# A change to a kernel

A Trainium2 kernel in Tile. Each change is traced through the code before it is run; then its result is given, and at the end why.

## The inputs

From the reference program:

~~~python
kernel_name = 'mk_adaln_d2_jaxref_r8_197e6f'
~~~

The reference program's inputs, by name, type and shape:

~~~text
L0_attn_x: float32 [16, 256, 128]
L0_attn_Wqkv: float32 [128, 384]
L0_attn_bqkv: float32 [384]
L0_attn_Wout: float32 [128, 128]
L0_attn_bout: float32 [128]
L0_attn_rel_emb: float32 [511, 8]
L0_ffn_router_w: float32 [128, 16]
L0_ffn_router_b: float32 [16]
L0_ffn_gate_up_proj: float32 [16, 128, 256]
L0_ffn_gate_up_bias: float32 [16, 256]
L0_ffn_down_proj: float32 [16, 128, 128]
L0_ffn_down_bias: float32 [16, 128]
L0_c: float32 [16, 128]
L0_wmod: float32 [128, 768]
L1_attn_Wk: float32 [128, 1024]
L1_attn_Wv: float32 [128, 1024]
L1_attn_Wo: float32 [1024, 128]
L1_attn_gate: float32 [16, 2]
L1_attn_freqs: float32 [16, 64]
L1_ffn_W_r: float32 [128, 128]
L1_ffn_W_k: float32 [128, 128]
L1_ffn_W_v: float32 [128, 128]
L1_ffn_mu_r: float32 [128]
L1_ffn_mu_k: float32 [128]
L1_c: float32 [16, 128]
L1_wmod: float32 [128, 768]
~~~

## The kernel

This version passes the check below. Parts that the changes do not touch are left out, as marked.

~~~python
import math
import struct
from contextlib import ExitStack
import concourse.bass as bass
import concourse.tile as tile
from concourse import mybir
from concourse.bass import ts
from concourse.masks import make_identity
from concourse._compat import with_exitstack
F32 = mybir.dt.float32
AF = mybir.ActivationFunctionType
ALU = mybir.AluOpType
AX = mybir.AxisListType
ENG = mybir.EngineType
IN_ORDER = {ENG.PE, ENG.DVE, ENG.Activation, ENG.Pool}
P = 128
B, T, D = 16, 256, 128
NIT = T // P
NCH = B // 2
EPS = 1e-5
NH, DH = 16, 8
NU, NS = 2, 2
NR = NU * NS
ONES = 16
QSCALE = 1.0 / math.sqrt(DH)
ROUTED = (2, 7)
NE, TOPK = 16, 4
ALPHA, LIMIT = 1.702, 7.0
GONE = -3.0e38
HD = 1024
NJ = HD // P
PHASE = 10.0
ROUND = 12582912.0
TWO_PI = 2.0 * math.pi
TWO_PI_IN = 6.283185
PI_IN = 3.1415925
TWO_PI_HI = 6.28125
TWO_PI_LO = TWO_PI - TWO_PI_HI
@with_exitstack
def tile_adaln_two_layers(ctx: ExitStack, tc: tile.TileContext, a: dict, out: bass.AP):
    nc = tc.nc
    const = ctx.enter_context(tc.tile_pool(name="const", bufs=1))
    small = ctx.enter_context(tc.tile_pool(name="small", bufs=4))
    def load(name, shape, src):
        t = const.tile(shape, F32, tag=name, name=name)
        nc.sync.dma_start(t, src)
        return t
    ident = const.tile([P, P], F32, tag="ident", name="ident")
    make_identity(nc, ident)
    neg_half4 = const.tile([P, 4], F32, tag="neg_half4", name="neg_half4")
    nc.gpsimd.memset(neg_half4, -0.5)
    neg_half = neg_half4[:, 0:NIT]
    neg_one = const.tile([P, 4], F32, tag="neg_one", name="neg_one")
    nc.gpsimd.memset(neg_one, -1.0)
    half_pi = const.tile([P, 1], F32, tag="half_pi", name="half_pi")
    ramp = const.tile([P, NE], F32, tag="ramp", name="ramp")
    inv_sqrt_t = const.tile([P, NIT], F32, tag="inv_sqrt_t", name="inv_sqrt_t")
    def later_constants():
        nc.gpsimd.memset(half_pi, math.pi / 2)
        nc.gpsimd.iota(ramp, [[-1, NE]], base=NE, channel_multiplier=0, allow_small_or_imprecise_dtypes=True)
        nc.gpsimd.iota(inv_sqrt_t, [[P, NIT]], base=1, channel_multiplier=1, allow_small_or_imprecise_dtypes=True)
        nc.gpsimd.tensor_tensor(inv_sqrt_t, inv_sqrt_t, neg_half, ALU.pow)
    setup_pool = tc.tile_pool(name="setup", bufs=1, side="right")
    setup = setup_pool.__enter__()
    cT0 = setup.tile([P, B], F32, tag="cT0", name="cT0")
    nc.sync.dma_start(cT0, a["c0T"])
    wmod0 = setup.tile([P, 6 * D], F32, tag="wmod0", name="wmod0")
    nc.sync.dma_start(wmod0, a["wmod0"])
    x = []
    for b in range(B):
        t = const.tile([P, NIT, D], F32, tag=f"x{b}", name=f"x{b}")
        x.append(t)
    def load_x(b, queue=nc.sync):
        queue.dma_start(x[b], a["x"][b].rearrange("(i p) d -> p i d", p=P))
# ... lines 75 to 91 left out
    gates = const.tile([P, NJ, 2], F32, tag="gates", name="gates")
# ... lines 93 to 100 left out
    def gated(dst, src, pool, tag):
        shape = list(dst.shape)
        sign = pool.tile(shape, F32, tag=f"{tag}_sign", name=f"{tag}_sign")
        nc.vector.tensor_scalar(sign, src, 0.0, 2.0, ALU.is_ge, ALU.mult)
        size = pool.tile(shape, F32, tag=f"{tag}_size", name=f"{tag}_size")
        nc.vector.scalar_tensor_tensor(size, sign, 1.0, src, ALU.subtract, ALU.mult)
        nc.vector.tensor_scalar(size, size, 0.25, None, ALU.max)
        nc.vector.scalar_tensor_tensor(dst, sign, 1.0, size, ALU.subtract, ALU.mult)
    mod = [const.tile([P, 6, B], F32, tag=f"mod{n}", name=f"mod{n}") for n in range(2)]
    gbT0, gaT1, gbT1 = (const.tile([P, B], F32, tag=nm, name=nm) for nm in ("gbT0", "gaT1", "gbT1"))
    def silu(n, c, pool):
        half = pool.tile([P, B], F32, tag=f"silu_half{n}", name=f"silu_half{n}")
        nc.vector.tensor_scalar(half, c, 0.5, None, ALU.mult)
        sc = pool.tile([P, B], F32, tag=f"silu{n}", name=f"silu{n}")
        nc.scalar.activation(sc, c, AF.Tanh, scale=0.5)
        nc.vector.scalar_tensor_tensor(sc, sc, 1.0, half, ALU.add, ALU.mult)
        return sc
    def modulation(n, wmod, sc, ks, psum):
        pm = psum.tile([P, len(ks), B], F32, tag="m", name=f"pmod{n}_{ks[0]}")
        for i, k in enumerate(ks):
            nc.tensor.matmul(pm[:, i, :], wmod[:, ts(k, D)], sc, start=True, stop=True)
        nc.vector.tensor_copy(mod[n][:, ks[0] : ks[-1] + 1, :], pm)
        for k in (1, 4):
            if k in ks:
                nc.vector.tensor_scalar(mod[n][:, k, :], mod[n][:, k, :], 1.0, None, ALU.add)
    def figures(c, tag):
        stats = small.tile([P, 4, nc.vector.BN_STATS_DIM], F32, tag="stats", name=f"stats_{tag}_{c}")
        mv = small.tile([P, 4, nc.vector.BN_AGGR_DIM], F32, tag="mv", name=f"mv_{tag}_{c}")
        for i in range(4):
            nc.vector.bn_stats(stats[:, i, :], x[2 * c + i // 2][:, i % 2, :])
            nc.vector.bn_aggr(mv[:, i, :], stats[:, i, :])
        return mv
    def normalizer(c, mv, pool, tag):
        rstd = pool.tile([P, 4], F32, tag=f"rstd_{tag}", name=f"rstd_{tag}_{c}")
        nc.gpsimd.tensor_scalar(rstd, mv[:, :, 1], EPS, None, ALU.add)
        nc.gpsimd.tensor_tensor(rstd, rstd, neg_half4, ALU.pow)
        off = pool.tile([P, 4], F32, tag=f"mean_{tag}", name=f"mean_{tag}_{c}")
        nc.gpsimd.tensor_tensor(off, mv[:, :, 0], neg_one, ALU.mult)
        nc.gpsimd.tensor_tensor(off, off, rstd, ALU.mult)
        return rstd, off
    def normed(c, scale_off, pool, tag, place="hn3"):
        rstd, off = scale_off
        hn = pool.tile([P, 4, D], F32, tag=place, name=f"hn_{tag}_{c}")
        for i in range(4):
            nc.scalar.activation(
                hn[:, i, :],
                x[2 * c + i // 2][:, i % 2, :],
                AF.Identity,
                bias=off[:, i : i + 1],
                scale=rstd[:, i : i + 1],
            )
        return hn
    def turned(c, hn, psum, tag):
        pt = psum.tile([P, 4, P], F32, tag="m", name=f"pln_{tag}_{c}")
        for i in range(4):
            nc.tensor.transpose(pt[:, i, :], hn[:, i, :], ident)
        return pt
    def modulated(c, pt, shift, scale, dsts):
        for k in range(2):
            b = 2 * c + k
            nc.scalar.activation(
                dsts[k],
                pt[:, 2 * k : 2 * k + 2, :].rearrange("p i t -> p (i t)"),
                AF.Identity,
                bias=mod[1][:, shift, b : b + 1],
                scale=mod[1][:, scale, b : b + 1],
            )
    with ExitStack() as moe_scope:
        moe_in = moe_scope.enter_context(tc.tile_pool(name="moe_in", bufs=1))
        hT2 = [moe_in.tile([P, 2, T], F32, tag=f"hT2_{c}", name=f"hT2_{c}") for c in range(NCH)]
        def load_moe(name, shape, src):
            t = moe_in.tile(shape, F32, tag=name, name=name)
            nc.sync.dma_start(t, src)
            return t
        w_gu = load_moe("w_gu", [P, NE, 2 * D], a["gate_up"].rearrange("e h f -> h e f"))
        b_gu = load_moe("b_gu", [P, 2, NE], a["gate_up_b"])
        w_dn = load_moe("w_dn", [P, NE, D], a["down"].rearrange("e i h -> i e h"))
        b_dn = load_moe("b_dn", [NE, D], a["down_b"])
        logits = moe_in.tile([P, 4 * NCH, NE], F32, tag="logits", name="logits")
        scores_of = moe_in.tile([P, 4 * NCH, NE], F32, tag="scores", name="scores")
        score = [scores_of[:, 4 * c : 4 * c + 4, :] for c in range(NCH)]
        logit = [logits[:, 4 * c : 4 * c + 4, :] for c in range(NCH)]
        def route(c, rt):
            m = 4 * (c - ROUTED[ROUTED.index(c) - 1] if c != ROUTED[0] else c + 1)
            lg = logits[:, 4 * c + 4 - m : 4 * c + 4, :]
            shape = [P, m, NE]
            def tl(nm):
                return rt.tile([P, m, NE], F32, tag=f"rt_{nm}", name=f"rt_{nm}_{c}")
            def tl1(nm, k=0):
                return rt.tile([P, m], F32, tag=f"rt_{nm}", name=f"rt_{nm}_{c}_{k}")
            def wide(t):
                return t.unsqueeze(2).to_broadcast(shape)
            left, top = lg, None
            for k in range(TOPK):
                yield "late"
                most = tl1(f"most{min(k, 1)}", k)
                nc.vector.tensor_reduce(most, left, AX.X, ALU.max)
                top = top if k else most
                at = tl("at")
                nc.vector.tensor_tensor(at, left, wide(most), ALU.is_equal)
                nc.vector.tensor_tensor(at, at, ramp.unsqueeze(1).to_broadcast(shape), ALU.mult)
                yield "late"
                first = tl1("first", k)
                nc.vector.tensor_reduce(first, at, AX.X, ALU.max)
                nc.vector.tensor_tensor(at, at, wide(first), ALU.is_equal)
                yield "late"
                rest = tl("left")
                nc.vector.scalar_tensor_tensor(rest, at, GONE, left, ALU.mult, ALU.add)
                left = rest
            yield "late"
            chosen = tl("chosen")
            nc.vector.tensor_tensor(chosen, left, lg, ALU.not_equal)
            e = tl("exp")
            nc.vector.tensor_tensor(e, lg, wide(top), ALU.subtract)
            nc.scalar.activation(e, e, AF.Exp)
            nc.vector.tensor_tensor(e, e, chosen, ALU.mult)
            yield "late"
            total = tl1("total")
            nc.vector.tensor_reduce(total, e, AX.X, ALU.add)
            nc.vector.reciprocal(total, total)
            nc.vector.tensor_tensor(scores_of[:, 4 * c + 4 - m : 4 * c + 4, :], e, wide(total), ALU.mult)
        cross = moe_scope.enter_context(tc.tile_pool(name="cross", bufs=2))
        wide_pool = moe_scope.enter_context(tc.tile_pool(name="wide", bufs=3))
        dram = moe_scope.enter_context(tc.tile_pool(name="moe_dram", bufs=2, space=bass.MemoryType.DRAM))
        SOME = 4
        scTs, rows_, wide = {}, {}, {}
        def spread_scores(c, psum):
            psc = psum.tile([NE, 4, P], F32, tag="m", name=f"psc_{c}")
            for i in range(4):
                nc.tensor.transpose(psc[:, i, :], score[c][:, i, :], ident)
            scTs[c] = cross.tile([NE, 2 * T], F32, tag="scT", name=f"scT_{c}")
            nc.scalar.activation(scTs[c], psc.rearrange("e i t -> e (i t)"), AF.Copy, scale=1.0 / ALPHA)
            rows_[c] = dram.tile([NE, 2 * T], F32, tag="rows", name=f"scores_{c}")
            nc.sync.dma_start(rows_[c], scTs[c])
        def widened(q):
            c, h = divmod(q, NE // SOME)
            wide[q] = wide_pool.tile([P, SOME, 2 * T], F32, tag="wide", name=f"wide_{q}")
            nc.sync.dma_start(wide[q], rows_[c][h * SOME : (h + 1) * SOME, :].partition_broadcast(P))
        with ExitStack() as scope:
            ap = scope.enter_context(tc.tile_pool(name="attn", bufs=2))
            ap1 = scope.enter_context(tc.tile_pool(name="attn1", bufs=1))
            rt = scope.enter_context(tc.tile_pool(name="route", bufs=2))
            p_m = scope.enter_context(tc.tile_pool(name="pa_m", bufs=8, space=bass.MemoryType.PSUM))
            scope.enter_context(tc.manual_schedule(engines=IN_ORDER))
            home = {"psum": p_m}
            def bank(shape, nm):
                return home["psum"].tile(shape, F32, tag="m", name=nm)
            v_aug = [ap1.tile([P, 4, NH, 32], F32, tag=f"v_aug{i}", name=f"v_aug{i}") for i in range(2)]
            maxima = [ap1.tile([P, NIT, P], F32, tag=f"maxima{i}", name=f"maxima{i}") for i in range(3)]
            SOON = B - 4
            ga = {
                some: [
                    pool.tile([P, 4 if some else SOON, D], F32, tag=f"{nm}{some}", name=f"{nm}{some}", bufs=1)
# ... lines 254 to 257 left out
            def gate_row(b, i):
                some = SOON if b >= SOON else 0
                return ga[some][i][:, b - some : b - some + 1, :].to_broadcast([P, NIT, D])
            def filled(i):
                nc.gpsimd.memset(v_aug[i], 0.0)
                nc.gpsimd.memset(v_aug[i][:, :, :, DH : DH + 1], 1.0)
            sc0 = silu(0, cT0, setup)
            def rest_of_setup():
# ... lines 266 to 268 left out
                rows = setup.tile([B, D], F32, tag="rows", name="rows")
                gated(rows, pg, setup, "rows")
                there = dram.tile([B, D], F32, tag="ga_rows", name="ga_rows", bufs=1)
# ... lines 272 to 276 left out
                bias = ap1.tile([P, D], F32, tag="bias", name="bias")
# ... lines 278 to 307 left out
            def row_maxima(n, s):
                mx = maxima[n % 3]
                for g in range(4):
                    nc.vector.tensor_reduce(mx[:, :, 32 * g + ONES], s[g], AX.X, ALU.max, negate=True)
                return mx
            def with_maxima(n, mx):
                b, r = rounds[n]
                c, k = divmod(b, 2)
                pm = bank([P, NIT, P], f"pmx_{n}")
                for i in range(NIT):
                    nc.tensor.transpose(pm[:, i, :], mx[:, i, :], ident)
                q2 = ap.tile([P, T], F32, tag="q2", name=f"q2_{n}")
                nc.vector.tensor_tensor(q2, qs[c][:, r, k, :], pm.rearrange("p i t -> p (i t)"), ALU.add)
                return q2
            def weights(n, q2):
                b, r = rounds[n]
                c, k = divmod(b, 2)
                e = ap.tile([P, 4, NIT, T], F32, tag="exp", name=f"exp_{n}")
# ... lines 326 to 339 left out
            def values(n, e):
# ... lines 341 to 355 left out
                if r == 0:
                    outs[b] = cross.tile([P, NU, T], F32, tag="o", name=f"o_{b}")
# ... lines 358 to 360 left out
                else:
                    upper = ap.tile([P, T], F32, tag="upper", name=f"upper_{n}")
                    nc.scalar.copy(upper, po)
                    nc.gpsimd.tensor_tensor(o, o, upper, ALU.add)
            def normalized(c, tag):
                stats = small.tile([P, 4, nc.vector.BN_STATS_DIM], F32, tag="stats", name=f"stats_{tag}_{c}")
                mv = small.tile([P, 4, nc.vector.BN_AGGR_DIM], F32, tag="mv", name=f"mv_{tag}_{c}")
                rstd = small.tile([P, 4], F32, tag="rstd", name=f"rstd_{tag}_{c}")
                hn = cross.tile([P, 4, D], F32, tag="hn4", name=f"hn_{tag}_{c}")
# ... lines 370 to 400 left out
            def project(c):
# ... lines 402 to 411 left out
                hT = ap.tile([P, 2, T], F32, tag="hT", name=f"hT_{c}")
                h2 = hT.rearrange("p k t -> p (k t)")
                scaled(c, hn, 0, 1, hT, "a0")
                qx = ap.tile([P, NR, 2, T], F32, tag="qx", name=f"qx_{c}")
                kx = ap.tile([P, NU, 2, T], F32, tag="kx", name=f"kx_{c}")
# ... lines 417 to 443 left out
            def attn_end(b):
# ... lines 445 to 452 left out
                inv = small.tile([P, NIT, NH], F32, tag="inv", name=f"inv_{b}")
                nc.vector.reciprocal(inv, heads_[:, :, :, DH])
                on = cross.tile([P, NIT, NH, DH], F32, tag="heads", name=f"heads_{b}")
# ... lines 456 to 462 left out
                oT = cross.tile([P, NIT, P], F32, tag="oT", name=f"oT_{b}")
# ... lines 464 to 470 left out
                y = cross.tile([P, NIT, D], F32, tag="y", name=f"y_{b}")
# ... lines 472 to 474 left out
            def routed(c):
                pl = bank([P, 4, NE], f"pl_{c}")
                h2 = hT2[c].rearrange("p k t -> p (k t)")
                for i in range(4):
                    nc.tensor.matmul(pl[:, i, :], h2[:, ts(i, P)], wr, start=True, stop=True)
                return pl
            def with_bias(c, pl):
                nc.vector.tensor_tensor(logit[c], pl, br_bc.unsqueeze(1).to_broadcast([P, 4, NE]), ALU.add)
# ... lines 483 to 496 left out
            def start(steps, rank=1):
                tasks.append([next(steps), steps, rank])
                tasks.sort(key=lambda t: t[2])
            def take_step(place, all_of_them=False):
                for t in list(tasks):
                    if t[0] == place:
                        t[0] = next(t[1], None)
                        if t[0] is None:
                            tasks.remove(t)
                        if not all_of_them:
                            return
            start(project(0), rank=0)
            take_step("dve")
# ... lines 510 to 515 left out
            def first_scores(c):
                yield "mid"
                spread_scores(c, p_m)
                if c == 0:
                    widened(0)
                    widened(1)
            q2s, es = {}, {}
            for n in range(len(rounds) + 2):
                if n < len(rounds):
# ... lines 525 to 530 left out
                    mx = row_maxima(n, s)
                else:
                    take_step("dve")
                if 1 <= n <= len(rounds):
                    es[n - 1] = weights(n - 1, q2s.pop(n - 1))
                if n >= 3 and rounds[n - 3][1] == NR - 1:
                    b = rounds[n - 3][0]
                    start(chunk_end(b // 2) if b % 2 else attn_end(b))
                if n >= 2:
                    values(n - 2, es.pop(n - 2))
                take_step("mid")
                take_step("end")
# ... lines 543 to 545 left out
                take_step("after", True)
                take_step("late")
            take_step("take", True)
        setup_pool.__exit__(None, None, None)
        late = ctx.enter_context(tc.tile_pool(name="late", bufs=1, side="right"))
        lp = ctx.enter_context(tc.tile_pool(name="norm1", bufs=2, side="right"))
        fp = ctx.enter_context(tc.tile_pool(name="figures1", bufs=NCH, side="right"))
        def load_late(name, shape, src):
            t = late.tile(shape, F32, tag=name, name=name)
            nc.sync.dma_start(t, src)
            return t
        w_k1 = load_late("w_k1", [P, HD], a["Wk"])
        w_v1 = load_late("w_v1", [P, HD], a["Wv"])
        w_assoc = load_late("w_assoc", [P, NJ, D], a["Wo"].rearrange("(j p) f -> p j f", p=P))
        with ExitStack() as scope:
            mp = scope.enter_context(tc.tile_pool(name="moe", bufs=2))
            mp3 = scope.enter_context(tc.tile_pool(name="moe3", bufs=3))
            behind = scope.enter_context(tc.tile_pool(name="behind", bufs=2))
            p_g, p_u, p_acc, p_m = (
                scope.enter_context(tc.tile_pool(name=nm, bufs=n, space=bass.MemoryType.PSUM))
                for nm, n in (("pe_g", 3), ("pe_u", 2), ("pe_acc", 2), ("pe_m", 1))
            )
            scope.enter_context(tc.manual_schedule(engines=IN_ORDER))
            N = 2 * T
            accs, work = {}, {}
            def gate_up(n):
                c, e = divmod(n, NE)
                h2 = hT2[c].rearrange("p k t -> p (k t)")
                pg = p_g.tile([P, N], F32, tag="g", name=f"pg_{n}")
                nc.tensor.matmul(pg, w_gu[:, e, 0 : 2 * D : 2], h2, start=True, stop=True)
                pu = p_u.tile([P, N], F32, tag="u", name=f"pup_{n}")
                nc.tensor.matmul(pu, w_gu[:, e, 1 : 2 * D : 2], h2, start=True, stop=True)
                g = mp3.tile([P, N], F32, tag="g", name=f"g_{n}")
                nc.vector.tensor_scalar(g, pg, b_gu[:, 0, e : e + 1], LIMIT, ALU.add, ALU.min)
                u = mp3.tile([P, N], F32, tag="u", name=f"u_{n}", bufs=4)
# ... lines 581 to 584 left out
            def act(n):
                c, e = divmod(n, NE)
                pg, u = work.pop(n)
                nc.vector.scalar_tensor_tensor(u, u, 1.0, pg, ALU.add, ALU.mult)
                nc.gpsimd.tensor_tensor(u, u, wide[n // SOME][:, n % SOME, :], ALU.mult)
                work[n] = u
            def down(n):
                c, e = divmod(n, NE)
                if e == 0:
                    accs[c] = p_acc.tile([P, N], F32, tag="acc", name=f"acc_{c}")
                    nc.tensor.matmul(accs[c], b_dn, scTs[c], start=True, stop=False)
                nc.tensor.matmul(accs[c], w_dn[:, e, :], work.pop(n), start=False, stop=(e == NE - 1))
            def chunk_end1(c):
                acc = accs.pop(c)
                pool, tag = (mp, "o") if c < NCH - 1 else (lp, "hn3")
                o = pool.tile([P, 2, T], F32, tag=tag, name=f"o_{c}")
                for k in range(2):
                    b = 2 * c + k
                    nc.scalar.activation(o[:, k, :], acc[:, ts(k, T)], AF.Identity, scale=gbT0[:, b : b + 1])
                return o
            def into_stream(c, o):
                pt = p_m.tile([P, 2, NIT, D], F32, tag="m", name=f"pmo_{c}")
                for k in range(2):
                    for i in range(NIT):
                        nc.tensor.transpose(pt[:, k, i, :], o[:, k, ts(i, P)], ident)
                for k in range(2):
                    b = 2 * c + k
                    nc.vector.tensor_tensor(x[b], pt[:, k], x[b], ALU.add)
            times = late.tile([P, T], F32, tag="v_first1", name="times")
            nc.gpsimd.iota(times, [[1, T]], base=0, channel_multiplier=0, allow_small_or_imprecise_dtypes=True)
            def prepare():
                cT1 = mp.tile([P, B], F32, tag="cT1", name="cT1", bufs=1)
                nc.sync.dma_start(cT1, a["c1T"])
                wmod1 = late.tile([P, 6 * D], F32, tag="phasor1", name="wmod1")
                nc.sync.dma_start(wmod1, a["wmod1"])
                yield
                yield
                sc1 = silu(1, cT1, behind)
                yield
                modulation(1, wmod1, sc1, tuple(range(6)), p_m)
                yield
                gated(gaT1, mod[1][:, 2, :], behind, "ga1")
                yield
                gated(gbT1, mod[1][:, 5, :], behind, "gb1")
                nc.vector.tensor_scalar(gbT1, gbT1, 0.5, None, ALU.mult)
                yield
                for p in range(NJ // 2):
                    theta = mp.tile([P, 2, T], F32, tag="theta", name=f"theta{p}", bufs=1)
# ... lines 633 to 635 left out
                    turns = mp.tile([P, 2, T], F32, tag="turns", name=f"turns{p}", bufs=1)
# ... lines 637 to 640 left out
                    for part in (TWO_PI_HI, TWO_PI_LO):
                        nc.vector.scalar_tensor_tensor(theta, turns, -part, theta, ALU.mult, ALU.add)
                        yield
                    nc.vector.tensor_scalar(rotor[:, 2 * p : 2 * p + 2, 1, :], theta, PI_IN, -PI_IN, ALU.min, ALU.max)
                    yield
                for j in range(NJ):
                    for w, i in ((w_pos, 0), (w_assoc, 1)):
                        nc.scalar.activation(w[:, j, :], w_assoc[:, j, :], AF.Copy, scale=gates[:, j, i : i + 1])
# ... lines 649 to 658 left out
                    yield
                tokens(0)
                yield
                pt = turned(0, hns.pop(0), p_m, "a1")
                yield
                into_tokens(0, pt)
                for j in range(2):
                    yield
                    turn_rotor(j)
                yield from first_steps()
            def first_steps():
                flat = hTs[0].rearrange("p k t -> p (k t)")
                for n in range(2):
                    another(late)
                    yield
                    pv = p_m.tile([P, 2, T], F32, tag="m", name=f"pv1_{n}")
                    nc.tensor.matmul(pv, w_v1[:, ts(n, P)], flat, start=True, stop=True)
                    v = late.tile([P, 2, T], F32, tag=f"v_first{n}", name=f"v_{n}")
                    nc.scalar.copy(v, pv)
                    firsts[n] = {"v": v}
                    yield
                    pk = p_m.tile([P, 2, T], F32, tag="m", name=f"pk1_{n}")
                    nc.tensor.matmul(pk, w_k1[:, ts(n, P)], flat, start=True, stop=True)
                    whole = mp.tile([P, 2, T], F32, tag="turns", name=f"whole_{n}", bufs=1)
                    nc.scalar.activation(whole, pk, AF.Copy, bias=ROUND)
                    off = whole
                    nc.vector.scalar_tensor_tensor(off, whole, ROUND, pk, ALU.subtract, ALU.subtract)
                    cs = phasor[n]
                    yield
                    nc.scalar.activation(cs[:, 1, :, 1:], off, AF.Sin, scale=-TWO_PI_IN)
                    yield
                    nc.scalar.activation(off, off, AF.Abs)
                    yield
                    nc.scalar.activation(cs[:, 0, :, 1:], off, AF.Sin, bias=half_pi, scale=-TWO_PI_IN)
                w = firsts[0]
                v2 = w["v"].unsqueeze(1).to_broadcast(both)
                bind = rotor[:, 0, :, :].unsqueeze(2).to_broadcast(both)
                w["pos"] = late.tile(both, F32, tag="bound_first", name="bound_pos_0")
                for s in range(2):
                    yield
                    nc.gpsimd.tensor_tensor(w["pos"][:, s], v2[:, s], bind[:, s], ALU.mult)
            hTs, figs, hns = {}, {}, {}
            def tokens(c):
                hns[c] = normed(c, figs.pop(c), lp, "a1")
            def into_tokens(c, pt):
                hTs[c] = lp.tile([P, 2, T], F32, tag="hT3", name=f"hT3_{c}")
                modulated(c, pt, 0, 1, [hTs[c][:, k, :] for k in range(2)])
            def turn_rotor(j):
                cos, sin = rotor[:, j, 0, :], rotor[:, j, 1, :]
                nc.scalar.activation(cos, sin, AF.Abs)
                nc.scalar.activation(cos, cos, AF.Sin, bias=half_pi, scale=-1.0)
                nc.scalar.activation(sin, sin, AF.Sin)
            both = [P, 2, 2, T]
            firsts = {}
            phasor = []
            def another(pool):
                i = len(phasor)
                phasor.append(pool.tile([P, 2, 2, T + 1], F32, tag=f"phasor{i}", name=f"phasor{i}"))
                nc.gpsimd.memset(phasor[i][:, :, :, 0:1], 0.0)
            rotor = late.tile([P, NJ, 2, T], F32, tag="rotor", name="rotor")
            w_pos = late.tile([P, NJ, D], F32, tag="w_pos", name="w_pos")
            rest_r, rest_k = (late.tile([P, 1], F32, tag=f"rest_{n}", name=f"rest_{n}") for n in "rk")
            wr_before, wk_before = (late.tile([P, D], F32, tag=f"w{n}_before", name=f"w{n}_before") for n in "rk")
            ready = prepare()
            home.update(psum=p_m)
            def last_end():
                c = NCH - 1
                for place in attn_end(2 * c + 1):
                    yield
                    if place != "end":
                        yield
                mv = figures(c, "f0")
                yield
                f = normalizer(c, mv, small, "f0")
                yield
                yield
# ... lines 735 to 741 left out
                with_bias(c, pl)
                yield from route(c, behind)
            tasks.append([None, last_end(), 1])
            def go_on():
                for t in tasks[:1]:
                    try:
                        next(t[1])
                    except StopIteration:
                        tasks.remove(t)
            total = NCH * NE
            for n in range(total + 4):
                if n < total:
                    gate_up(n)
                if 1 <= n <= total:
# ... lines 756 to 767 left out
                if e == 7 and 1 <= c < NCH - 1:
                    spread_scores(c + 1, p_m)
                if n % SOME == 0 and n + 2 * SOME < total:
                    widened(n // SOME + 2)
                if n >= 1:
                    go_on()
                if n > 2 * NE:
                    next(ready, None)
                if n == total:
                    assert next(ready, None) is None
    with ExitStack() as scope:
        hp = scope.enter_context(tc.tile_pool(name="holo", bufs=2))
        hp1 = scope.enter_context(tc.tile_pool(name="holo1", bufs=1))
        p_mem, p_keep, ps_m, p_out, p_x = (
            scope.enter_context(tc.tile_pool(name=nm, bufs=n, space=bass.MemoryType.PSUM))
            for nm, n in (("ph_mem", 1), ("ph_keep", 1), ("ph_m", 2), ("ph_out", 1), ("ph_x", 2))
        )
        scope.enter_context(tc.manual_schedule(engines=IN_ORDER))
        two_ones = struct.unpack("<f", struct.pack("<I", 0x3F803F80))[0]
        keep_words = p_keep.tile([P, 4, T // 2], F32, tag="keep", name="keep")
# ... lines 788 to 790 left out
        another(hp1)
        pos, work = {}, firsts
        steps = [(c, j) for c in range(NCH) for j in range(NJ)]
        def projected(n):
            c, j = steps[n]
            hT = hTs[c].rearrange("p k t -> p (k t)")
            pk = ps_m.tile([P, 2 * T], F32, tag="m", name=f"pk1_{n}")
            pv = ps_m.tile([P, 2 * T], F32, tag="m", name=f"pv1_{n}")
            whole = hp.tile([P, 2 * T], F32, tag="whole", name=f"whole_{n}")
            v = hp.tile([P, 2, T], F32, tag="v", name=f"v_{n}")
            def keys():
                nc.tensor.matmul(pk, w_k1[:, ts(j, P)], hT, start=True, stop=True)
                nc.scalar.activation(whole, pk, AF.Copy, bias=ROUND)
            def values():
                nc.tensor.matmul(pv, w_v1[:, ts(j, P)], hT, start=True, stop=True)
                nc.scalar.copy(v.rearrange("p k t -> p (k t)"), pv)
# ... lines 807 to 809 left out
        def phases(n):
            w = work[n]
            off = hp.tile([P, 2, T], F32, tag="off", name=f"off_{n}")
            flat = off.rearrange("p k t -> p (k t)")
            nc.vector.scalar_tensor_tensor(flat, w["whole"], ROUND, w["pk"], ALU.subtract, ALU.subtract)
            cs = phasor[n % 3]
            nc.scalar.activation(cs[:, 1, :, 1:], off, AF.Sin, scale=-TWO_PI_IN)
            nc.scalar.activation(off, off, AF.Abs)
            nc.scalar.activation(cs[:, 0, :, 1:], off, AF.Sin, bias=half_pi, scale=-TWO_PI_IN)
        def rot(n):
            return rotor[:, steps[n][1], :, :].unsqueeze(2).to_broadcast(both)
        def binders(n):
            w = work[n]
            v2 = w["v"].unsqueeze(1).to_broadcast(both)
            for nm, bind in (("pos", rot(n)), ("assoc", phasor[n % 3][:, :, :, 0:T])):
                if nm not in w:
                    w[nm] = hp.tile(both, F32, tag=f"bound_{nm}", name=f"bound_{nm}_{n}")
                    nc.gpsimd.tensor_tensor(w[nm], v2, bind, ALU.mult)
        def summed(n, nm, dst):
            nc.vector.tensor_tensor_scan(
                dst.rearrange("p s k t -> p (s k t)"),
                keep.rearrange("p s t -> p (s t)"),
                work[n][nm].rearrange("p s k t -> p (s k t)"),
                0.0,
                ALU.mult,
                ALU.add,
            )
        def out_project(n, i, w, m):
            c, j = steps[n]
            if c not in pos:
                pos[c] = p_out.tile([P, 2 * T], F32, tag="out", name=f"pout_{c}")
            for k in range(2):
                nc.tensor.matmul(
                    pos[c],
                    w[:, j, :],
                    m[:, k, :, :].rearrange("p k t -> p (k t)"),
                    start=(j == 0 and i == 0 and k == 0),
                    stop=(j == NJ - 1 and i == (n < len(steps) - 1) and k == 1),
                )
        def gated_out(c):
            po = pos.pop(c)
            o = hp.tile([P, 2, T], F32, tag="oT3", name=f"oT3_{c}")
            for k in range(2):
                b = 2 * c + k
                nc.scalar.activation(o[:, k, :], po[:, ts(k, T)], AF.Identity, scale=gaT1[:, b : b + 1])
            return o
        def with_tokens_first(c, o, nm, home=None):
            pool, tag = home or (p_x, "m")
            pt = pool.tile([P, 2, NIT, D], F32, tag=tag, name=f"{nm}_{c}")
            for k in range(2):
                for i in range(NIT):
                    nc.tensor.transpose(pt[:, k, i, :], o[:, k, ts(i, P)], ident)
            return pt
        def into_stream(b, pt):
            for i in range(NIT):
                nc.vector.scalar_tensor_tensor(
                    x[b][:, i, :], pt[:, i, :], inv_sqrt_t[:, i : i + 1], x[b][:, i, :], ALU.mult, ALU.add
                )
        shifted = []
        for i in range(2):
            t = hp1.tile([P, 2, T + 1], F32, tag=f"shifted{i}", name=f"shifted{i}")
            nc.gpsimd.memset(t[:, :, 0:1], 0.0)
            shifted.append(t)
        mix = {}
        def mixed(c, w_now, w_before, nm, p=None):
            hz = shifted[c % 2]
            if p is None:
                p = p_x.tile([P, 2, T], F32, tag="m", name=f"{nm}_{c}")
            nc.tensor.matmul(p, w_now, hz[:, :, 1:], start=True, stop=False)
            nc.tensor.matmul(p, w_before, hz[:, :, 0:T], start=False, stop=True)
            mix[c] = p
        def mix_means(c):
            total, less = (hp.tile([P, 4], F32, tag=f"{nm}_f1", name=f"{nm}_f1_{c}") for nm in ("total", "less"))
            unused = hp.tile([P, D], F32, tag="unused", name=f"unused_{c}", bufs=1)
            for i in range(4):
                nc.scalar.activation(unused, x[2 * c + i // 2][:, i % 2, :], AF.Copy, accum_out=total[:, i : i + 1])
            nc.scalar.activation(less, total, AF.Copy, scale=-1.0 / D)
            mix[c] = unused, less
        def mix_figures(c):
            unused, less = mix[c]
            off = hp.tile([P, 4], F32, tag="off_f1", name=f"off_f1_{c}")
            for i in range(4):
                nc.scalar.activation(
                    unused,
                    x[2 * c + i // 2][:, i % 2, :],
                    AF.Square,
                    bias=less[:, i : i + 1],
                    accum_out=off[:, i : i + 1],
                )
            mix[c] = less, off
        def mix_spread(c):
            less, off = mix[c]
            rstd = hp.tile([P, 4], F32, tag="rstd_f1", name=f"rstd_f1_{c}")
            nc.gpsimd.tensor_scalar(rstd, off, 1.0 / D, EPS, ALU.mult, ALU.add)
            nc.gpsimd.tensor_tensor(rstd, rstd, neg_half4, ALU.pow)
            nc.gpsimd.tensor_tensor(less, less, rstd, ALU.mult)
            mix[c] = rstd, less
        def mix_norm(c):
            mix[c] = normed(c, mix[c], hp, "f1", "hn_f1")
        def mix_tokens(c):
            hz = shifted[c % 2]
            modulated(c, mix[c], 3, 4, [hz[:, k, 1:] for k in range(2)])
        def mix_squares(c):
            ka = hp.tile([P, 2, T], F32, tag="ka", name=f"ka_{c}")
            nc.scalar.activation(ka, mix[c], AF.Relu)
            nc.scalar.activation(ka, ka, AF.Square)
            mix[c, "ka"] = ka
        def mix_sigmoid(c):
            r = hp.tile([P, 2, T], F32, tag="r", name=f"r_{c}")
            nc.scalar.activation(r, mix[c], AF.Tanh, scale=0.5)
            for k in range(2):
                half = gbT1[:, 2 * c + k : 2 * c + k + 1]
                nc.scalar.activation(r[:, k, :], r[:, k, :], AF.Identity, bias=half, scale=half)
            mix[c, "r"] = r
        def mix_values(c, pv=None):
            if pv is None:
                pv = p_x.tile([P, 2, T], F32, tag="m", name=f"pv2_{c}")
            nc.tensor.matmul(pv, w_v, mix.pop((c, "ka")), start=True, stop=True)
            mix[c] = pv
        def mix_gated(c, k):
            pv, r = mix[c], mix[c, "r"]
            nc.vector.tensor_tensor(r[:, k, :], pv[:, k, :], r[:, k, :], ALU.mult)
        def mix_out(b, pt):
            nc.vector.tensor_tensor(x[b], pt, x[b], ALU.add)
            nc.sync.dma_start(out[b].rearrange("(i p) d -> p i d", p=P), x[b])
        def last_half(b, o, psum):
            k = b % 2
            hz = shifted[(b // 2) % 2][:, k, :]
            def bank(nm, shape=(P, NIT, D)):
                return psum.tile(list(shape), F32, tag="m", name=f"{nm}_last{k}")
            def tile_(nm, shape=(P, T)):
                return hp1.tile(list(shape), F32, tag=f"{nm}_last{k}", name=f"{nm}_last{k}")
# ... lines 942 to 945 left out
            stats = tile_("stats", (P, NIT, nc.vector.BN_STATS_DIM))
            mv = tile_("mv", (P, NIT, nc.vector.BN_AGGR_DIM))
            for i in range(NIT):
                nc.vector.bn_stats(stats[:, i, :], x[b][:, i, :])
                nc.vector.bn_aggr(mv[:, i, :], stats[:, i, :])
            yield
            rstd, off = tile_("rstd", (P, NIT)), tile_("off", (P, NIT))
            nc.gpsimd.tensor_tensor(off, mv[:, :, 0], neg_one[:, 0:NIT], ALU.mult)
            nc.gpsimd.tensor_scalar(rstd, mv[:, :, 1], EPS, None, ALU.add)
            nc.gpsimd.tensor_tensor(rstd, rstd, neg_half, ALU.pow)
            nc.gpsimd.tensor_tensor(off, off, rstd, ALU.mult)
            yield
            hn = tile_("hn", (P, NIT, D))
            for i in range(NIT):
                nc.scalar.activation(
                    hn[:, i, :], x[b][:, i, :], AF.Identity, bias=off[:, i : i + 1], scale=rstd[:, i : i + 1]
                )
            pln = bank("pln")
# ... lines 964 to 990 left out
            py = bank("py2")
            for i in range(NIT):
                nc.tensor.transpose(py[:, i, :], r[:, ts(i, P)], ident)
            mix_out(b, py)
            yield
        last = len(steps) - 1
        binders(0)
        for n in range(last + 2):
            c, j = divmod(n, NJ)
            now = c - 1 if 1 <= c <= NCH - 1 and j >= 2 else None
            mixing = now is not None
            gone = c - 2 if c >= 2 else None
            if n + 2 <= last:
                projected(n + 2)
            if n == 0:
                pt = with_tokens_first(NCH - 1, o, "pmo")
            if j == 4 and c + 1 < NCH:
                into_tokens(c + 1, pt_tokens)
            if gone is not None and j == 1:
                mix_sigmoid(gone)
            if mixing and j == 5:
# ... lines 1012 to 1016 left out
            if n <= last:
                mem = p_mem.tile(both, F32, tag="mem", name=f"mem_{n}")
                m_pos = hp.tile(both, F32, tag="m_pos", name=f"m_pos_{n}")
                m_assoc = hp.tile(both, F32, tag="sum_assoc", name=f"sum_assoc_{n}", bufs=3)
                work[n]["m"] = m_assoc
                if n:
                    summed(n, "assoc", m_assoc)
                summed(n, "pos", mem)
                nc.vector.tensor_tensor(m_pos, mem, rot(n), ALU.mult)
                if n == 0:
                    summed(n, "assoc", m_assoc)
            if 1 <= n <= last + 1:
                m = work.pop(n - 1)["m"]
                nc.gpsimd.tensor_tensor(m, m, phasor[(n - 1) % 3][:, :, :, 1:], ALU.mult)
            if n + 1 <= last:
                binders(n + 1)
            if 1 <= n <= last + 1:
                out_project(n - 1, 1, w_assoc, m)
                if n == last + 1:
                    out_project(last, 0, w_pos, m_pos)
                if j == 0:
                    o = gated_out(c - 1)
            if n + 2 <= last:
                phases(n + 2)
            if n + 2 < NJ:
                turn_rotor(n + 2)
            if n < last:
                out_project(n, 0, w_pos, m_pos)
            if n == 0:
                for k in range(2):
                    b = 2 * (NCH - 1) + k
                    nc.vector.tensor_tensor(x[b], pt[:, k], x[b], ALU.add)
            if n == 1:
                mv = figures(NCH - 1, "a1")
            if n == 2:
                figs[NCH - 1] = normalizer(NCH - 1, mv, fp, "a1")
            if j == 0 and 1 <= c < NCH:
                pho = with_tokens_first(c - 1, o, "pho")
            if j == 1 and gone is not None:
                mix_values(gone)
            if j in (1, 2) and c:
                into_stream(2 * (c - 1) + j - 1, pho[:, j - 1])
            if j == 1 and c + 1 < NCH and n > 1 or n == 2:
                tokens(c + 1)
            if mixing and j == 2:
                mix_means(now)
            if j == 3 and c + 1 < NCH:
                pt_tokens = turned(c + 1, hns.pop(c + 1), p_x, "a1")
            if mixing and j == 3:
                mix_figures(now)
            if gone is not None and j in (3, 4):
                mix_gated(gone, j - 3)
            if mixing and j == 4:
                mix_spread(now)
            if mixing and j == 5:
                mix[now] = turned(now, mix[now], p_x, "f1")
            if gone is not None and j == 5:
                py = with_tokens_first(gone, mix.pop((gone, "r")), "py2")
            if gone is not None and j in (6, 7):
                mix_out(2 * gone + j - 6, py[:, j - 6])
            if mixing and j == 6:
                mixed(now, wk_now, wk_before, "pk2")
            if mixing and j == 7 and n < last:
                mixed(now, wr_now, wr_before, "pr2")
        gone = NCH - 2
        left = p_mem.tile(both, F32, tag="mem", name="left")
        halves = [last_half(2 * (NCH - 1) + k, o, (p_x, ps_m)[k]) for k in range(2)]
        for part in range(6):
            for half in halves:
                next(half)
            if part == 0:
                mixed(gone, wr_now, wr_before, "pr2", left[:, 0])
                mix_sigmoid(gone)
                mix_values(gone, left[:, 1])
            if part == 1:
                for k in range(2):
                    mix_gated(gone, k)
                py = with_tokens_first(gone, mix.pop((gone, "r")), "py2", (p_out, "out"))
            if part == 2:
                for k in range(2):
                    mix_out(2 * gone + k, py[:, k])
def _layout(inputs):
# ... lines 1099 to 1101 left out
    def at_heads(v):
        o = np.zeros(v.shape[:-1] + (NU, 4, 32), f)
        v = v.reshape(v.shape[:-1] + (NU, NS, 4, DH))
        for s in range(NS):
            o[..., :, :, s * DH : (s + 1) * DH] = v[..., :, s, :, :]
        return o
    of_head = np.zeros((4, 32, NS), f)
    for s in range(NS):
        of_head[:, s * DH : (s + 1) * DH, s] = 1.0
    def paired(v):
        return v.reshape(v.shape[:-1] + (NU, NS, 4, DH)).swapaxes(-3, -2).reshape(v.shape)
# ... lines 1113 to 1154 left out
def kernel(**inputs):
# ... lines 1156 to 1161 left out
    for name, v in _layout(inputs).items():
        arrays[f"in_{name}_dram"] = v
        args[name] = nc.dram_tensor(
            f"in_{name}_dram", v.shape, _mybir.dt.from_np(v.dtype), kind="ExternalInput"
        ).ap()
    out = nc.dram_tensor("out_0_dram", (B, T, D), F32, kind="ExternalOutput").ap()
# ... lines 1168 to 1172 left out
~~~

## The check

Each version is built for the chip and then run in the instruction-level simulator with its race detector on. The run must end, and the outputs must be finite and agree with the reference within bounds. A version can fail by a data race, a semaphore race, a deadlock, NaN or inf, wrong values, a read of memory that it has not written, or a refusal by the build. The simulator fills memory that was never written with NaN and refuses most reads of bytes that still belong to an earlier tile. Tile gives a tile its slot at its first write; tiles of one tag take their slots in the order in which the code first writes them, while other ready work may be reordered; a deadlock over slots is found when the kernel is built.

## Change 1, to the kernel above

~~~diff
--- before.py
+++ after.py
@@ -185,7 +185,7 @@
             lg = logits[:, 4 * c + 4 - m : 4 * c + 4, :]
             shape = [P, m, NE]
             def tl(nm):
-                return rt.tile([P, m, NE], F32, tag=f"rt_{nm}", name=f"rt_{nm}_{c}")
+                return rt.tile([P, m, NE], F32, tag=f"rt_{nm}", name=f"rt_{nm}_{c}", bufs=2 if nm == "left" else None)
             def tl1(nm, k=0):
                 return rt.tile([P, m], F32, tag=f"rt_{nm}", name=f"rt_{nm}_{c}_{k}")
             def wide(t):
@@ -560,7 +560,7 @@
         with ExitStack() as scope:
             mp = scope.enter_context(tc.tile_pool(name="moe", bufs=2))
             mp3 = scope.enter_context(tc.tile_pool(name="moe3", bufs=3))
-            behind = scope.enter_context(tc.tile_pool(name="behind", bufs=2))
+            behind = scope.enter_context(tc.tile_pool(name="behind", bufs=1))
             p_g, p_u, p_acc, p_m = (
                 scope.enter_context(tc.tile_pool(name=nm, bufs=n, space=bass.MemoryType.PSUM))
                 for nm, n in (("pe_g", 3), ("pe_u", 2), ("pe_acc", 2), ("pe_m", 1))
@@ -597,7 +597,7 @@
             def chunk_end1(c):
                 acc = accs.pop(c)
                 pool, tag = (mp, "o") if c < NCH - 1 else (lp, "hn3")
-                o = pool.tile([P, 2, T], F32, tag=tag, name=f"o_{c}")
+                o = pool.tile([P, 2, T], F32, tag=tag, name=f"o_{c}", bufs=1 if tag == "o" else None)
                 for k in range(2):
                     b = 2 * c + k
                     nc.scalar.activation(o[:, k, :], acc[:, ts(k, T)], AF.Identity, scale=gbT0[:, b : b + 1])
@@ -662,7 +662,7 @@
                 pt = turned(0, hns.pop(0), p_m, "a1")
                 yield
                 into_tokens(0, pt)
-                for j in range(2):
+                for j in range(NJ):
                     yield
                     turn_rotor(j)
                 yield from first_steps()
@@ -692,11 +692,14 @@
                     nc.scalar.activation(cs[:, 0, :, 1:], off, AF.Sin, bias=half_pi, scale=-TWO_PI_IN)
                 w = firsts[0]
                 v2 = w["v"].unsqueeze(1).to_broadcast(both)
-                bind = rotor[:, 0, :, :].unsqueeze(2).to_broadcast(both)
-                w["pos"] = late.tile(both, F32, tag="bound_first", name="bound_pos_0")
-                for s in range(2):
-                    yield
-                    nc.gpsimd.tensor_tensor(w["pos"][:, s], v2[:, s], bind[:, s], ALU.mult)
+                for nm, bind in (
+                    ("pos", rotor[:, 0, :, :].unsqueeze(2).to_broadcast(both)),
+                    ("assoc", phasor[0][:, :, :, 0:T]),
+                ):
+                    w[nm] = late.tile(both, F32, tag=f"bound_first_{nm}", name=f"bound_{nm}_0")
+                    for s in range(2):
+                        yield
+                        nc.gpsimd.tensor_tensor(w[nm][:, s], v2[:, s], bind[:, s], ALU.mult)
             hTs, figs, hns = {}, {}, {}
             def tokens(c):
                 hns[c] = normed(c, figs.pop(c), lp, "a1")
@@ -822,9 +825,8 @@
             w = work[n]
             v2 = w["v"].unsqueeze(1).to_broadcast(both)
             for nm, bind in (("pos", rot(n)), ("assoc", phasor[n % 3][:, :, :, 0:T])):
-                if nm not in w:
-                    w[nm] = hp.tile(both, F32, tag=f"bound_{nm}", name=f"bound_{nm}_{n}")
-                    nc.gpsimd.tensor_tensor(w[nm], v2, bind, ALU.mult)
+                w[nm] = hp.tile(both, F32, tag=f"bound_{nm}", name=f"bound_{nm}_{n}")
+                nc.gpsimd.tensor_tensor(w[nm], v2, bind, ALU.mult)
         def summed(n, nm, dst):
             nc.vector.tensor_tensor_scan(
                 dst.rearrange("p s k t -> p (s k t)"),
@@ -878,16 +880,16 @@
             nc.tensor.matmul(p, w_now, hz[:, :, 1:], start=True, stop=False)
             nc.tensor.matmul(p, w_before, hz[:, :, 0:T], start=False, stop=True)
             mix[c] = p
-        def mix_means(c):
-            total, less = (hp.tile([P, 4], F32, tag=f"{nm}_f1", name=f"{nm}_f1_{c}") for nm in ("total", "less"))
+        def mix_means(c, pool=hp):
+            total, less = (pool.tile([P, 4], F32, tag=f"{nm}_f1", name=f"{nm}_f1_{c}") for nm in ("total", "less"))
             unused = hp.tile([P, D], F32, tag="unused", name=f"unused_{c}", bufs=1)
             for i in range(4):
                 nc.scalar.activation(unused, x[2 * c + i // 2][:, i % 2, :], AF.Copy, accum_out=total[:, i : i + 1])
             nc.scalar.activation(less, total, AF.Copy, scale=-1.0 / D)
             mix[c] = unused, less
-        def mix_figures(c):
+        def mix_figures(c, pool=hp):
             unused, less = mix[c]
-            off = hp.tile([P, 4], F32, tag="off_f1", name=f"off_f1_{c}")
+            off = pool.tile([P, 4], F32, tag="off_f1", name=f"off_f1_{c}")
             for i in range(4):
                 nc.scalar.activation(
                     unused,
@@ -897,9 +899,9 @@
                     accum_out=off[:, i : i + 1],
                 )
             mix[c] = less, off
-        def mix_spread(c):
+        def mix_spread(c, pool=hp):
             less, off = mix[c]
-            rstd = hp.tile([P, 4], F32, tag="rstd_f1", name=f"rstd_f1_{c}")
+            rstd = pool.tile([P, 4], F32, tag="rstd_f1", name=f"rstd_f1_{c}")
             nc.gpsimd.tensor_scalar(rstd, off, 1.0 / D, EPS, ALU.mult, ALU.add)
             nc.gpsimd.tensor_tensor(rstd, rstd, neg_half4, ALU.pow)
             nc.gpsimd.tensor_tensor(less, less, rstd, ALU.mult)
@@ -994,7 +996,6 @@
             mix_out(b, py)
             yield
         last = len(steps) - 1
-        binders(0)
         for n in range(last + 2):
             c, j = divmod(n, NJ)
             now = c - 1 if 1 <= c <= NCH - 1 and j >= 2 else None
@@ -1038,18 +1039,19 @@
                     o = gated_out(c - 1)
             if n + 2 <= last:
                 phases(n + 2)
-            if n + 2 < NJ:
-                turn_rotor(n + 2)
             if n < last:
                 out_project(n, 0, w_pos, m_pos)
             if n == 0:
                 for k in range(2):
                     b = 2 * (NCH - 1) + k
                     nc.vector.tensor_tensor(x[b], pt[:, k], x[b], ALU.add)
-            if n == 1:
-                mv = figures(NCH - 1, "a1")
-            if n == 2:
-                figs[NCH - 1] = normalizer(NCH - 1, mv, fp, "a1")
+            if n == 3:
+                mix_means(NCH - 1, fp)
+            if n == 4:
+                mix_figures(NCH - 1, fp)
+            if n == 5:
+                mix_spread(NCH - 1, fp)
+                figs[NCH - 1] = mix.pop(NCH - 1)
             if j == 0 and 1 <= c < NCH:
                 pho = with_tokens_first(c - 1, o, "pho")
             if j == 1 and gone is not None:
~~~

### Trace

1. The diff, hunk by hunk.
   - `tl(nm)` in `route`: tag `rt_left` gets `bufs=2`, and other tags get `bufs=None`, in pools `rt` or `behind`.
   - `behind` goes from 2 to 1 buffers. It serves `silu(1, ...)`, two `gated` calls and `route(7, behind)`.
   - `chunk_end1`: tag `o` in `mp` goes from 2 slots to 1; `hn3` in `lp` is unchanged.
   - `prepare`: `turn_rotor(j)` runs for 8 values of j instead of 2.
   - `first_steps`: the `assoc` product for step 0 is added, with tags `bound_first_pos` and `bound_first_assoc` in `late`.
   - `binders` loses its `if nm not in w` guard, and the call `binders(0)` goes.
   - `mix_means`, `mix_figures` and `mix_spread` take a pool argument.
   - Loop: `turn_rotor(n + 2)` goes. `figures`/`normalizer` at n = 1, 2 become `mix_*` calls at n = 3, 4, 5 in `fp`.

2. `route` with one slot for most tags. Can a live tile lose its slot, or its successor wait for ever? For c = 7, m = 4*(7-2) = 20, so tiles are [128,20,16], 1280 bytes.
   - `left`: k=0 reads `lg` and writes slot A; k=1 reads A and writes B; k=2 reads B and writes A; k=3 reads A and writes B. Each write needs only the tile before the one being read to be finished. `chosen` reads B afterwards. Two slots suffice, and exactly two are kept.
   - `at`: its last reader is `scalar_tensor_tensor(rest, at, GONE, left, ...)`, traced before the next `tl("at")` is written.
   - `most0` is written once (k=0) and kept as `top`. `most1` is written for k=1..3 and read before the next write. `first` likewise.
   - `exp`, `chosen` and `total` are allocated once per call. Only chunk 7 uses `behind` for routing in the printed lines.
   All these readers precede the next writer in program order, so no wait points forward.

3. Other users of `behind`: `silu_half1`, `silu1`, `ga1_sign`, `ga1_size`, `gb1_sign` and `gb1_size` are distinct tags, each allocated once. One slot each serves. Lines 735-741 and 649-658 are left out.

4. Tag `o` with one slot. `chunk_end1(c)` writes it on ScalarE and `into_stream(c, o)` reads it with four transposes. A deadlock needs `chunk_end1(c+1)` ahead of `into_stream(c, o)` in the code. `down` finishes an accumulator once per 16 trips, so successive `chunk_end1` calls are about 16 trips apart. The call sites are in the left-out lines 756-767, so the distance to `into_stream` is not seen. No printed line places the read 16 trips late.

5. Steps of `prepare`. Does it still end before the holographic part needs its results?
   - `next(ready, None)` runs for n = 33..131, 99 times, plus one inside the assert at n = 128: 100 calls.
   - The assert accepts a bare yield too, since both give None, so it would not catch an overrun.
   - Printed yields: 6 before the theta loop, 3 per p for 4 values (12), at least one in the weights part (8 if per j), 2 around `tokens(0)`/`turned`, 8 for the rotor, 5 per n for 2 values (10), and 4 for the products. That is about 50.
   - The additions are 6 rotor yields and 2 product yields, 8 in total. Left-out lines 633-640 and 649-658 would have to hold about 50 more yields to overrun. Nothing printed points there.

6. Rotor. Do all eight pairs have sines' arguments ready? `rotor[:, 2 * p : 2 * p + 2, 1, :]` is written for p = 0..3, covering j = 0..7, before the rotor loop. `turn_rotor(j)` takes Abs into cos, then Sin with `half_pi`, then Sin in place. Each j is turned once now, because the later call is removed; no doubly applied Sin arises. The first later readers of pairs 1 and 7, `rot(1)` in `binders(1)` at n = 0 and `rot(7)` in `binders(7)` at n = 6, come after. The clamp to ±`PI_IN` is unchanged.

7. The new `assoc` product.
   - `phasor[0]` is allocated and column 0 cleared by `another(late)` in `first_steps`, n = 0. Columns 1..256 are written by the two Sin activations. Both halves precede the product, which reads columns 0..255 of `phasor[0][:, s]`.
   - Shapes: `w[nm][:, s]` is [128,2,256], `v2[:, s]` [128,2,256], `bind[:, s]` [128,2,256]. All are SBUF float32, which GpSimd may access.
   - Halves s = 0, 1 together fill the whole tile that `summed(0, "assoc", m_assoc)` reads. Tile's dependency tracking supplies the GpSimd-to-VectorE wait, across the pool scope too, since `late` stays open.
   - Overwrite of `phasor[0]`: `phases(3)` runs at n = 1, after the product and after the multiply with `phasor[(n - 1) % 3][:, :, :, 1:]`, which is traced earlier in trip 1.

8. `binders(0)` is removed. Who writes `work[0]`? `work = firsts`, and `firsts[0]` now carries `v`, `pos` and `assoc`. `firsts[1]` carries `v`; `binders(1)` at n = 0 creates both its tiles in `hp`. No other n had a prebuilt product, so dropping the guard changes nothing. Middle trip n = 30: `binders(31)` writes the second `hp` slot while 30's is summed. Last trip: n = 62 calls `binders(63)`; n = 63 calls none.

9. Statistics for chunk 7. `x[14]` and `x[15]` get their last MoE addition at n = 0 on VectorE; the first new read is at n = 3 on ScalarE, tracked by Tile.
   - n = 3: `total` = sum, `less` = -mean. n = 4: `off` = sum of (x - mean)². n = 5: `rstd` = (off/128 + EPS)^-0.5, `less` = -mean * rstd.
   - `normed` wants (rstd, off) with off = -mean * rstd, so the pair has the same meaning as from `normalizer`.
   - `figs[7]` is popped by `tokens(7)` at c = 6, j = 1, n = 49, long after n = 5.
   - Does `mix[7]` clash? At n = 3..5, `now` is None, and the entry is popped at n = 5. `unused` has one slot, last used at n = 4; its next owner is `mix_means(0)` at n = 10.
   - The `fp` tags `total_f1`, `less_f1`, `off_f1` and `rstd_f1` each hold one tile among 8 slots and are disjoint from the same-named `hp` tags.
   - At n = 2 `tokens(1)` uses `figs[1]`, not chunk 7's entry.

10. Space. Growth in `late` is one more [128,2,2,256] tile, 4096 bytes. `fp` gains 4 tags * 8 slots of 16 bytes, 512, or 1024 if rounded to 32. In the MoE scope the savings are 3*1280 = 3840 (`at`, `chosen`, `exp`), 4*80 = 320 for the small route tiles, 6*64 = 384 for silu/gated and 2048 for `o`: 6592 bytes. That exceeds 5120. The holo scope grows by the full 5120 without savings, but the roughly 100 KiB of `moe_in`, `wide` and MoE work tiles is gone there, against about 80 KiB of `hp`/`hp1`. A full total cannot be formed from the printed lines.

11. ScalarE neighbours. The added Abs/Sin calls work on their own rotor slices, between `into_tokens(0, pt)` and `first_steps`. The single `pe_m` bank is released by `into_tokens` before them, and each `pv`/`pk` is used up within its own step. No PSUM tile is newly held across a yield.

12. Weighing. No fault was found in the printed lines. The riskiest new access is the early read of `phasor[0][:, :, :, 0:T]`, closed by the memset in `another(late)` and the Sin writes to `cs[:, 0, :, 1:]` before it. Residual doubt lies in the unseen yields of `prepare`, the unseen place of `into_stream(c, o)` and the space total. The forecast is a pass.

Verdict before the run: it passes the check (chance of passing: 85 in 100).

### Result

The version passed the check. It also gave the right result on a Trainium2 chip.

## Why change 1 passed

A near version deadlocked:

~~~text
DeadlockException: Deadlock detected!
Tile rt_left_7_4932 (needed by I-4933, InstTensorScalarPtr from kernel.py::208) is waiting for a slot of tag 'rt_left' of pool 'behind' (bufs=1); all of that tag's slots are held by rt_left_7_4866.
Tile wide_9_4996 (needed by I-4997, InstDMACopy from kernel.py::238) is waiting for a slot of tag 'wide' of pool 'wide' (bufs=3); all of that tag's slots are held by wide_6_4761, wide_7_4838, wide_8_4930.
Tile pg_27_4968 (needed by I-4969, InstMatmult from kernel.py::575) is waiting for a slot of tag 'g' of pool 'pe_g' (bufs=3); all of that tag's slots are held by pg_24_4917, pg_25_4934, pg_26_4952.
[cut]
~~~

From that version to this one:

~~~diff
--- before.py
+++ after.py
@@ -186,5 +186,5 @@
             shape = [P, m, NE]
             def tl(nm):
-                return rt.tile([P, m, NE], F32, tag=f"rt_{nm}", name=f"rt_{nm}_{c}")
+                return rt.tile([P, m, NE], F32, tag=f"rt_{nm}", name=f"rt_{nm}_{c}", bufs=2 if nm == "left" else None)
             def tl1(nm, k=0):
                 return rt.tile([P, m], F32, tag=f"rt_{nm}", name=f"rt_{nm}_{c}_{k}")
@@ -598,5 +598,5 @@
                 acc = accs.pop(c)
                 pool, tag = (mp, "o") if c < NCH - 1 else (lp, "hn3")
-                o = pool.tile([P, 2, T], F32, tag=tag, name=f"o_{c}")
+                o = pool.tile([P, 2, T], F32, tag=tag, name=f"o_{c}", bufs=1 if tag == "o" else None)
                 for k in range(2):
                     b = 2 * c + k
~~~

The easiest place to break is the chain `left = rest` in `route(c, behind)`. One instruction, `nc.vector.scalar_tensor_tensor(rest, at, GONE, left, ALU.mult, ALU.add)`, reads the old `left` tile and first writes the new one, so from k = 1 on two tiles of tag `rt_left` are live at once. `bufs=2 if nm == "left" else None` gives that tag two slots although the pool `behind` now has one. Tag `at` needs only one: it is updated in place, and that same instruction is its last reader.

The near version lacked that override. Its message names the pair: `rt_left_7_4932`, needed by I-4933 (`InstTensorScalarPtr`), waits for a slot of tag `rt_left` in `behind` (bufs=1), held by `rt_left_7_4866`. That tile is freed only after its last reader, which is I-4933 itself. That these are the tiles of k = 1 and k = 0 is likely, since k = 0 reads `lg` and needs no second slot. The waits on `wide_9` and `pg_27` likely follow from it.

The rule is Tile's slot allocation at first write, given with the check and confirmed by the message. Before the change `behind` had two slots for every tag. The passing run, on the chip too, settles the rest.

The trace in hindsight. Step 2 decided it: it walked the slots of `left` through k = 0 to 3, m = 20 and 1280 bytes recounted, and found that two suffice. Step 12, however, named the `phasor[0]` read as the riskiest access, not this chain.

One false detail, step 8: "Last trip: n = 62 calls `binders(63)`". That call is the last one, but `range(last + 2)` with last = 63 ends at n = 64. Its conclusion stands.

Recounted and right: 100 calls and about 50 printed yields (step 5), n = 49 and n = 10 (step 9), 6592 against 5120 bytes (step 10).

Steps 4, 5 and 10 rested partly on left-out lines; the pass settles the place of `into_stream`, the yields of `prepare` and the space total.

To carry over. When a pool is cut to one buffer, look for each tag where a single instruction reads the old tile and first writes the next one, as in `left = rest`; such a tag needs two slots of its own.
